# A change to a kernel

A Trainium2 kernel in Tile for eight cores. Each change is traced through the code before it is run; then its result is given, and at the end why.

## The inputs

From the reference program:

~~~python
kernel_name = 'mk_seq_postln_d1_jaxref_r8_d2a7df'
_drawn_inputs = setup_float32
def setup_float32(seed: int=0):
    np.random.seed(seed)
    _w = jnp.asarray
    def _L0_attn_setup():
        import jax, jax.numpy as jnp
        import numpy as np
        B, N, DIM = (2, 256, 128)
        H = 16
        HD = DIM // H
        key = jax.random.key(0)
        ks = jax.random.split(key, 4)
        x = jax.random.normal(ks[0], (B, N, DIM), dtype=jnp.float32)
        w_qkv = jax.random.normal(ks[1], (DIM, 3 * DIM), dtype=jnp.float32) / np.sqrt(DIM)
        w_proj = jax.random.normal(ks[2], (DIM, DIM), dtype=jnp.float32) / np.sqrt(DIM)
        b_proj = jax.random.normal(ks[3], (DIM,), dtype=jnp.float32) * 0.01
        return {'x': x, 'w_qkv': w_qkv, 'w_proj': w_proj, 'b_proj': b_proj}
    _L0_attn_in = _L0_attn_setup()
    def _L0_ffn_setup():
        import jax, jax.numpy as jnp
        import numpy as np
        D_MODEL = 128
        H_SHARED = 256
        H_ROUTED = 128
        N_EXPERTS = 8
        TOP_K = 2
        key = jax.random.key(0)
        ks = jax.random.split(key, 8)
        B, T = (2, 256)
        sc_d = 1.0 / np.sqrt(D_MODEL)
        sc_hs = 1.0 / np.sqrt(H_SHARED)
        sc_hr = 1.0 / np.sqrt(H_ROUTED)
        return {'x': jax.random.normal(ks[0], (B, T, D_MODEL), dtype=jnp.float32), 'router_w': jax.random.normal(ks[1], (N_EXPERTS, D_MODEL), dtype=jnp.float32) * sc_d, 'router_bias': jnp.zeros((N_EXPERTS,), dtype=jnp.float32), 'sw1': jax.random.normal(ks[2], (D_MODEL, H_SHARED), dtype=jnp.float32) * sc_d, 'sw3': jax.random.normal(ks[3], (D_MODEL, H_SHARED), dtype=jnp.float32) * sc_d, 'sw2': jax.random.normal(ks[4], (H_SHARED, D_MODEL), dtype=jnp.float32) * sc_hs, 'ew1': jax.random.normal(ks[5], (N_EXPERTS, D_MODEL, H_ROUTED), dtype=jnp.float32) * sc_d, 'ew2': jax.random.normal(ks[6], (N_EXPERTS, H_ROUTED, D_MODEL), dtype=jnp.float32) * sc_hr}
    _L0_ffn_in = _L0_ffn_setup()
    _d = {'L0_attn_x': _L0_attn_in['x'], 'L0_attn_w_qkv': _L0_attn_in['w_qkv'], 'L0_attn_w_proj': _L0_attn_in['w_proj'], 'L0_attn_b_proj': _L0_attn_in['b_proj'], 'L0_ffn_router_w': _L0_ffn_in['router_w'], 'L0_ffn_router_bias': _L0_ffn_in['router_bias'], 'L0_ffn_sw1': _L0_ffn_in['sw1'], 'L0_ffn_sw3': _L0_ffn_in['sw3'], 'L0_ffn_sw2': _L0_ffn_in['sw2'], 'L0_ffn_ew1': _L0_ffn_in['ew1'], 'L0_ffn_ew2': _L0_ffn_in['ew2']}
    _x0 = _d['L0_attn_x']
    _d['L0_attn_x'] = jax.random.normal(jax.random.fold_in(jax.random.key(0), 1), (8, 1024, 128), dtype=_x0.dtype)
    del _x0
    return _d
def setup_float32(seed=0):
    import zlib
    import numpy as np
    out = dict(_drawn_inputs(seed))
    spreads = {'L0_ffn_router_bias': (0.0, 0.1)}
    factors = {}
    for name, (base, spread) in spreads.items():
        noise = np.random.default_rng([zlib.crc32(name.encode()), seed]).standard_normal(out[name].shape)
        drawn = base * np.exp(spread * noise) if base else spread * noise
        out[name] = jnp.asarray(drawn.astype(out[name].dtype))
    for name, factor in factors.items():
        out[name] = (out[name] * factor).astype(out[name].dtype)
    return out
def setup_inputs():
    return {k: jnp.asarray(v).astype(jnp.bfloat16) for k, v in setup_float32(0).items()}
~~~

## The kernel

This version passes the check below.

~~~python
import concourse.tile as tile
from concourse import bass, mybir
from concourse.masks import make_identity
from concourse.kernels.custom_comms.mesh import tile_mesh_allgather_device
BF = mybir.dt.bfloat16
F32 = mybir.dt.float32
I32 = mybir.dt.int32
I16 = mybir.dt.int16
ACTF = mybir.ActivationFunctionType
OP = mybir.AluOpType
ET = mybir.EngineType
NT = 1024
H = 16
HD = 8
D = 128
E = 8
LOG2E = 1.4426950408889634
LN2 = 0.6931471805599453
QS = (HD ** -0.5) * LOG2E * 128.0
ESC = LN2 / 128.0
PA = 0.33203125
PB = 0.66796875
BLOCKS = [(0, 4), (4, 2), (6, 2)]
NDVE = [[2, 8, 8, 8], [2, 2, 2, 2], [2, 2, 2, 0]]
def input_shard_spec():
    return {"L0_attn_x": (("core_a", "core_b", "hbm"), None, None)}
def kernel(tc, ins, outs):
    nc = tc.nc
    out = outs[0]
    x = ins["L0_attn_x"]
    with (
        tc.sbuf_pool(name="const", bufs=1) as cp,
        tc.sbuf_pool(name="pp", bufs=8) as pp,
        tc.sbuf_pool(name="dp", bufs=4) as dp,
        tc.sbuf_pool(name="work", bufs=2) as wp,
        tc.psum_pool(name="psa", bufs=2) as psa,
        tc.psum_pool(name="psd", bufs=1) as psd,
        tc.psum_pool(name="pav", bufs=1) as pav,
        tc.psum_pool(name="pm", bufs=2) as pm,
        tc.tile_pool(name="dr", bufs=2, space=bass.MemoryType.DRAM) as dr,
        tc.manual_schedule(engines={ET.PE, ET.Activation}),
    ):
        X = cp.tile([128, 8, D], BF, name="X")
        xr = x[0].rearrange("(p t) c -> p t c", t=8)
        W = cp.tile([128, 384], BF, name="W")
        nc.sync.dma_start(out=X[:, 0:4, :], in_=xr[:, 0:4, :])
        nc.scalar.dma_start(out=W[:], in_=ins["L0_attn_w_qkv"][:, :])
        nc.sync.dma_start(out=X[:, 4:8, :], in_=xr[:, 4:8, :])
        rw8 = cp.tile([8, 128], BF, name="rw8")
        nc.sync.dma_start(out=rw8[:], in_=ins["L0_ffn_router_w"][:, :])
        rbias = cp.tile([128, 8], BF, name="rbias")
        nc.sync.dma_start(out=rbias[:], in_=ins["L0_ffn_router_bias"][:].unsqueeze(0).to_broadcast([128, 8]))
        bproj = cp.tile([1, D], BF, name="bproj")
        nc.sync.dma_start(out=bproj[:], in_=ins["L0_attn_b_proj"][:].unsqueeze(0))
        Wp = cp.tile([128, D], BF, name="Wp")
        nc.sync.dma_start(out=Wp[:], in_=ins["L0_attn_w_proj"][:, :])
        sw1 = cp.tile([128, 256], BF, name="sw1")
        nc.sync.dma_start(out=sw1[:], in_=ins["L0_ffn_sw1"][:, :])
        sw3 = cp.tile([128, 256], BF, name="sw3")
        nc.sync.dma_start(out=sw3[:], in_=ins["L0_ffn_sw3"][:, :])
        sw2 = cp.tile([128, 2, D], BF, name="sw2")
        nc.sync.dma_start(out=sw2[:], in_=ins["L0_ffn_sw2"].rearrange("(k p) d -> p k d", p=128))
        ew1 = cp.tile([128, E, 128], BF, name="ew1")
        nc.sync.dma_start(out=ew1[:], in_=ins["L0_ffn_ew1"].rearrange("e d h -> d e h"))
        ew2 = cp.tile([128, E, D], BF, name="ew2")
        nc.sync.dma_start(out=ew2[:], in_=ins["L0_ffn_ew2"].rearrange("e h d -> h e d"))
        ident = cp.tile([128, 128], BF, name="ident")
        make_identity(nc, ident[:])
        Wpad = cp.tile([128, 2, H, 32], BF, name="Wpad")
        nc.vector.memset(Wpad[:], 0.0)
        identf = cp.tile([128, 128], F32, name="identf")
        make_identity(nc, identf[:])
        ones1 = cp.tile([1, 128], BF, name="ones1")
        nc.vector.memset(ones1[:], 1.0)
        magic = cp.tile([128, 4], I32, name="magic")
        nc.vector.memset(magic[:], 0x5F3759DF)
        Va = cp.tile([128, 8, H, 32], BF, name="Va")
        nc.gpsimd.memset(Va[:], 1.0)
        VA = cp.tile([128, 8, H, 32], BF, name="VA")
        VB = cp.tile([128, 8, H, 32], BF, name="VB")
        nc.gpsimd.memset(VA[:], PA)
        nc.gpsimd.memset(VB[:], PB)
        xT = cp.tile([128, 8, 128], BF, name="xT")
        xTf = xT[:].rearrange("c t p -> c (t p)")
        QT = cp.tile([128, 4, NT], BF, name="QT")
        KT = cp.tile([128, 4, NT], BF, name="KT")
        def xpose(hf, eng):
            xps = pm.tile([128, 4, 128], BF, name="xps", tag="m")
            for t in range(4):
                nc.tensor.transpose(xps[:, t, :], X[:, hf * 4 + t, :], ident[:])
            if eng == "a":
                nc.scalar.copy(xT[:, hf * 4:hf * 4 + 4, :], xps[:])
            else:
                nc.vector.tensor_copy(out=xT[:, hf * 4:hf * 4 + 4, :], in_=xps[:])
        def emit_qk(g, qk, half, eng, pool=pm, tag="m"):
            p = pool.tile([128, 512], F32, name="qkps", tag=tag)
            lhs = Wpad[:, qk, 4 * g:4 * g + 4, :].rearrange("c j d -> c (j d)")
            nc.tensor.matmul(p[:], lhsT=lhs, rhs=xTf[:, half * 512:half * 512 + 512], start=True, stop=True)
            o = (QT if qk == 0 else KT)[:, g, half * 512:half * 512 + 512]
            sc = QS if qk == 0 else 1.0
            if eng == "a":
                nc.scalar.activation(out=o, in_=p[:], func=ACTF.Copy, scale=sc)
            elif qk == 0:
                nc.vector.tensor_scalar(out=o, in0=p[:], scalar1=sc, scalar2=None, op0=OP.mult)
            else:
                nc.vector.tensor_copy(out=o, in_=p[:])
        def emit_v(hf):
            vps = pm.tile([128, 4, 128], F32, name="vps", tag="m")
            for t in range(4):
                nc.tensor.matmul(vps[:, t, :], lhsT=xT[:, hf * 4 + t, :], rhs=W[:, 256:384], start=True, stop=True)
            k = slice(hf * 4, hf * 4 + 4)
            nc.vector.tensor_copy(out=Va[:, k, :, 0:8], in_=vps[:].rearrange("p t (h d) -> p t h d", h=H))
            nc.gpsimd.tensor_scalar(out=VA[:, k, :, 0:8], in0=Va[:, k, :, 0:8], scalar1=PA, scalar2=1.0, op0=OP.mult, op1=OP.mult)
            nc.gpsimd.tensor_scalar(out=VB[:, k, :, 0:8], in0=Va[:, k, :, 0:8], scalar1=PB, scalar2=1.0, op0=OP.mult, op1=OP.mult)
        O = cp.tile([128, 8, H, HD], BF, name="O")
        def rsqrt(dst, var, n):
            a = wp.tile([128, n], F32, name="rs_a")
            nc.vector.tensor_scalar(out=a[:], in0=var, scalar1=1e-5, scalar2=None, op0=OP.add)
            b = wp.tile([128, n], I32, name="rs_b")
            nc.vector.tensor_scalar(out=b[:], in0=a[:].bitcast(I32), scalar1=1, scalar2=None, op0=OP.logical_shift_right)
            nc.vector.tensor_tensor(out=dst.bitcast(I32), in0=magic[:, 0:n], in1=b[:], op=OP.subtract)
            for _ in range(2):
                c = wp.tile([128, n], F32, name="rs_c")
                nc.vector.tensor_tensor(out=c[:], in0=dst, in1=dst, op=OP.mult)
                nc.vector.scalar_tensor_tensor(out=c[:], in0=c[:], scalar=-0.5, in1=a[:], op0=OP.mult, op1=OP.mult)
                nc.vector.scalar_tensor_tensor(out=dst, in0=c[:], scalar=1.5, in1=dst, op0=OP.add, op1=OP.mult)
        def layernorm(dst, y, n):
            st = wp.tile([128, n, 6], F32, name="ln_st")
            mv = wp.tile([128, n, 2], F32, name="ln_mv")
            rs = wp.tile([128, n], F32, name="ln_rs")
            for t in range(n):
                nc.vector.bn_stats(out=st[:, t, :], in_=y[:, t, :])
            for t in range(n):
                nc.vector.bn_aggr(out=mv[:, t, :], in_=st[:, t, :])
            rsqrt(rs[:], mv[:, :, 1], n)
            for t in range(n):
                nc.vector.tensor_scalar(
                    out=dst[:, t, :], in0=y[:, t, :], scalar1=mv[:, t, 0:1], scalar2=rs[:, t:t + 1],
                    op0=OP.subtract, op1=OP.mult,
                )
        def ffn(t0, T, mode):
            N = T * 128
            ds = lambda i: bass.ts(i, 128)
            sx = str(T)
            def bank(shape, dt, name):
                return pm.tile(shape, dt, name=name, tag="m")
            atp = bank([128, T, 128], BF, "atp")
            for t in range(T):
                nc.tensor.transpose(atp[:, t, :], O[:, t0 + t, :, :].rearrange("p h d -> p (h d)"), ident[:])
            aT = wp.tile([128, T, 128], BF, name="aT" + sx)
            nc.vector.tensor_copy(out=aT[:], in_=atp[:])
            yield 2
            yp = bank([128, T, D], F32, "yp")
            for t in range(T):
                nc.tensor.matmul(yp[:, t, :], lhsT=ident[:], rhs=X[:, t0 + t, :], start=True, stop=False)
                nc.tensor.matmul(yp[:, t, :], lhsT=ones1[:], rhs=bproj[:], start=False, stop=False)
                nc.tensor.matmul(yp[:, t, :], lhsT=aT[:, t, :], rhs=Wp[:], start=False, stop=True)
            y1 = wp.tile([128, T, D], F32, name="y1" + sx, bufs=1)
            layernorm(y1, yp, T)
            yield 5
            ytp = bank([128, T, 128], F32, "ytp")
            for t in range(T):
                nc.tensor.transpose(ytp[:, t, :], y1[:, t, :], identf[:])
            yT = wp.tile([128, N], BF, name="yT" + sx, bufs=1)
            yTf = wp.tile([128, T, 128], F32, name="yTf" + sx, bufs=1)
            if mode == "tail":
                nc.scalar.copy(yT[:], ytp[:].rearrange("d t p -> d (t p)"))
                nc.vector.tensor_copy(out=yTf[:], in_=ytp[:])
            else:
                nc.vector.tensor_copy(out=yTf[:], in_=ytp[:])
                nc.gpsimd.tensor_copy(out=yT[:], in_=yTf[:].rearrange("d t p -> d (t p)"))
            yield 3
            rp = bank([128, T, E], F32, "rp")
            for t in range(T):
                nc.tensor.matmul(rp[:, t, :], lhsT=yTf[:, t, :], rhs=rwT[:], start=True, stop=True)
            yield 1
            th = wp.tile([128, T, E], F32, name="th" + sx)
            nc.scalar.activation(out=th[:], in_=rp[:], func=ACTF.Tanh, scale=0.5)
            s = wp.tile([128, T, E], F32, name="s" + sx)
            nc.vector.tensor_scalar(out=s[:], in0=th[:], scalar1=0.5, scalar2=0.5, op0=OP.mult, op1=OP.add)
            sel = wp.tile([128, T, E], F32, name="sel" + sx)
            nc.vector.tensor_tensor(out=sel[:], in0=s[:], in1=rbf[:].unsqueeze(1).to_broadcast([128, T, E]), op=OP.add)
            top = wp.tile([128, T, 8], F32, name="top" + sx)
            for t in range(T):
                nc.vector.max(out=top[:, t, :], in_=sel[:, t, :])
            nc.vector.memset(top[:, :, 2:8], -3.0e38)
            rep = wp.tile([128, T, E], F32, name="rep" + sx)
            for t in range(T):
                nc.vector.match_replace(out=rep[:, t, :], in_to_replace=top[:, t, :], in_values=sel[:, t, :], imm_value=-3.3e38)
            mask = wp.tile([128, T, E], F32, name="mask" + sx)
            nc.vector.tensor_tensor(out=mask[:], in0=rep[:], in1=sel[:], op=OP.not_equal)
            gs = wp.tile([128, T, E], F32, name="gs" + sx)
            nc.vector.tensor_tensor(out=gs[:], in0=mask[:], in1=s[:], op=OP.mult)
            den = wp.tile([128, T], F32, name="den" + sx)
            nc.vector.tensor_reduce(out=den[:], in_=gs[:], axis=mybir.AxisListType.X, op=OP.add)
            ok = wp.tile([128, T], F32, name="ok" + sx)
            nc.vector.tensor_scalar(out=ok[:], in0=den[:], scalar1=1e-9, scalar2=None, op0=OP.is_gt)
            de = wp.tile([128, T], F32, name="de" + sx)
            nc.vector.tensor_scalar(out=de[:], in0=den[:], scalar1=1e-9, scalar2=None, op0=OP.add)
            rc = wp.tile([128, T], F32, name="rc" + sx)
            nc.vector.reciprocal(out=rc[:], in_=de[:])
            nc.vector.tensor_tensor(out=rc[:], in0=rc[:], in1=ok[:], op=OP.mult)
            hh = wp.tile([128, T], F32, name="hh" + sx)
            nc.vector.tensor_scalar(out=hh[:], in0=ok[:], scalar1=-0.5, scalar2=0.5, op0=OP.mult, op1=OP.add)
            c1 = wp.tile([128, T, E], F32, name="c1" + sx)
            nc.vector.tensor_tensor(out=c1[:], in0=gs[:], in1=rc[:].unsqueeze(2).to_broadcast([128, T, E]), op=OP.mult)
            c2 = wp.tile([128, T, E], F32, name="c2" + sx)
            nc.vector.tensor_tensor(out=c2[:], in0=mask[:], in1=hh[:].unsqueeze(2).to_broadcast([128, T, E]), op=OP.mult)
            comb = wp.tile([128, T, E], BF, name="comb" + sx)
            nc.vector.tensor_tensor(out=comb[:], in0=c1[:], in1=c2[:], op=OP.add)
            SH = wp.tile([128, 2, N], BF, name="SH" + sx, bufs=1)
            def shared(k):
                ap_ = bank([128, N], F32, "ap_")
                nc.tensor.matmul(ap_[:], lhsT=sw1[:, k * 128:k * 128 + 128], rhs=yT[:], start=True, stop=True)
                bp = bank([128, N], F32, "bp")
                nc.tensor.matmul(bp[:], lhsT=sw3[:, k * 128:k * 128 + 128], rhs=yT[:], start=True, stop=True)
                yield 1
                ta = wp.tile([128, N], F32, name="ta" + sx, bufs=1)
                nc.scalar.activation(out=ta[:], in_=ap_[:], func=ACTF.Tanh, scale=0.5)
                u = wp.tile([128, N], F32, name="u" + sx, bufs=1)
                nc.vector.scalar_tensor_tensor(out=u[:], in0=ta[:], scalar=1.0, in1=ap_[:], op0=OP.add, op1=OP.mult)
                nc.vector.scalar_tensor_tensor(out=SH[:, k, :], in0=u[:], scalar=0.5, in1=bp[:], op0=OP.mult, op1=OP.mult)
                yield 3
            G = wp.tile([128, E, N], BF, name="G" + sx, bufs=1)
            GC = wp.tile([128, E, N], BF, name="GC" + sx, bufs=1)
            per = 1024 // N
            def gelu_mm(e0):
                hp = psa.tile([128, per, N], F32, name="hp" + sx, tag="s")
                for i in range(per):
                    nc.tensor.matmul(hp[:, i, :], lhsT=ew1[:, e0 + i, :], rhs=yT[:], start=True, stop=True)
                return hp
            def gelu_act(e0, hp):
                nc.scalar.activation(out=G[:, e0:e0 + per, :], in_=hp[:], func=ACTF.Gelu)
            def gelus():
                for e0 in range(0, E, per):
                    gelu_act(e0, gelu_mm(e0))
            if mode == "tail":
                yield 0
                gelus()
            for k in range(2):
                yield from shared(k)
            if mode == "tail":
                for e in range(E):
                    cb = bank([128, T, 128], F32, "cb")
                    for t in range(T):
                        nc.tensor.matmul(cb[:, t, :], lhsT=comb[:, t, e:e + 1].to_broadcast([128, 128]), rhs=ident[:], start=True, stop=True)
                    nc.vector.tensor_tensor(out=GC[:, e, :], in0=G[:, e, :], in1=cb[:].rearrange("m t p -> m (t p)"), op=OP.mult)
            else:
                ctp = bank([T * E, 128], BF, "ctp")
                nc.tensor.transpose(ctp[:], comb[:].rearrange("p t e -> p (t e)"), ident[:])
                cts = wp.tile([T * E, 128], BF, name="cts" + sx)
                nc.vector.tensor_copy(out=cts[:], in_=ctp[:])
                cbd = dr.tile([T * E, 128], BF, name="cbd" + sx)
                nc.sync.dma_start(out=cbd[:], in_=cts[:])
                cbs = wp.tile([128, T, E, 128], BF, name="cbs" + sx, bufs=1)
                nc.sync.dma_start(out=cbs[:].rearrange("q t e p -> q (t e) p"), in_=cbd[:].unsqueeze(0).to_broadcast([128, T * E, 128]))
                if mode == "late":
                    yield "late"
                else:
                    yield 6
                if mode == "late":
                    gelus()
                else:
                    for e0 in range(0, E, per):
                        inject.append((lambda e0=e0: gelu_mm(e0), lambda hp, e0=e0: gelu_act(e0, hp)))
                    yield 6
                for e in range(E):
                    eng = nc.gpsimd if e % 3 == 2 else nc.vector
                    eng.tensor_tensor(out=GC[:, e, :].rearrange("h (t p) -> h t p", t=T), in0=G[:, e, :].rearrange("h (t p) -> h t p", t=T), in1=cbs[:, :, e, :], op=OP.mult)
                yield 6
            op_ = bank([128, T, D], F32, "op_")
            for t in range(T):
                nc.tensor.matmul(op_[:, t, :], lhsT=yT[:, ds(t)], rhs=ident[:], start=True, stop=False)
                for k in range(2):
                    nc.tensor.matmul(op_[:, t, :], lhsT=SH[:, k, ds(t)], rhs=sw2[:, k, :], start=False, stop=False)
                for e in range(E):
                    nc.tensor.matmul(op_[:, t, :], lhsT=GC[:, e, ds(t)], rhs=ew2[:, e, :], start=False, stop=(e == E - 1))
            zo = wp.tile([128, T, D], BF, name="zo" + sx)
            layernorm(zo, op_, T)
            ev = wp.tile([128, 8, T * D], BF, name="ev" + sx, bufs=1)
            tile_mesh_allgather_device(
                tc, ev[:], zo[:].rearrange("p t c -> p (t c)"), "R p f -> S p R f", replica_groups=[list(range(8))])
            nc.sync.dma_start(
                out=out.rearrange("r (p t) c -> p r t c", t=8)[:, :, t0:t0 + T, :],
                in_=ev[:].rearrange("p r (t c) -> p r t c", t=T))
            yield 0
        steps = []
        for b, (t0, T) in enumerate(BLOCKS):
            r = 4 // T
            for g in range(4):
                slots = [(b, g, kg, j) for kg in range(8 // r) for j in range(4)]
                nd = NDVE[b][g]
                lim = len(slots) - 4
                dv = set()
                for i in range(nd):
                    dv.add(int((i + 0.5) * lim / nd))
                acts = [s for i, s in enumerate(slots) if i not in dv]
                dves = [(i, s) for i, s in enumerate(slots) if i in dv]
                assert len(acts) % 2 == 0
                for i in range(0, len(acts), 2):
                    pos = slots.index(acts[i + 1])
                    dd = []
                    while dves and dves[0][0] <= pos:
                        dd.append(dves.pop(0)[1])
                    steps.append(dict(b=b, g=g, acts=acts[i:i + 2], dves=dd, last=(i + 2 >= len(acts))))
                assert not dves
        NS = len(steps)
        S = {}
        def score(dst, slot):
            b, g, kg, j = slot
            t0, T = BLOCKS[b]
            r, w = 4 // T, T * 128
            R = slice(32 * j, 32 * j + 32)
            for kk in range(r):
                kt = kg * r + kk
                nc.tensor.matmul(
                    dst[:, kk * w:kk * w + w], lhsT=KT[R, g, kt * 128:kt * 128 + 128],
                    rhs=QT[R, g, t0 * 128:t0 * 128 + w], start=True, stop=True)
        def scores(i):
            t = psa.tile([128, 2, 512], F32, name="sc", tag="s")
            for u, slot in enumerate(steps[i]["acts"]):
                score(t[:, u, :], slot)
            S[i] = t
            SD[i] = []
            for slot in steps[i]["dves"]:
                td = psd.tile([128, 512], F32, name="sd", tag="d")
                score(td[:], slot)
                SD[i].append(td)
        SD = {}
        avt = {}
        cnt = {}
        def av(slot, rhs_list):
            b, g, kg, j = slot
            t0, T = BLOCKS[b]
            r, w = 4 // T, T * 128
            if (b, g) not in avt:
                avt[(b, g)] = pav.tile([128, 512], F32, name="avt", tag="av")
            A = avt[(b, g)]
            h = 4 * g + j
            for kk in range(r):
                kt = kg * r + kk
                c = cnt.get((b, g, j), 0)
                cnt[(b, g, j)] = c + 1
                for n, (V, P) in enumerate(rhs_list):
                    nc.tensor.matmul(
                        A[32 * j:32 * j + 32, 0:w], lhsT=V[:, kt, h, :], rhs=P[:, kk * w:kk * w + w],
                        start=(c == 0 and n == 0), stop=(c == 7 and n == len(rhs_list) - 1),
                        tile_position=(0, 32 * j))
        def finish_group(b, g):
            t0, T = BLOCKS[b]
            w = T * 128
            A = avt.pop((b, g))
            As = wp.tile([128, 512], BF, name="As")
            nc.vector.tensor_copy(out=As[:, 0:w], in_=A[:, 0:w])
            return As
        def finish_group2(b, g, As):
            t0, T = BLOCKS[b]
            tp = pm.tile([128, T, 4, 32], BF, name="tp", tag="m")
            for t in range(T):
                nc.tensor.transpose(tp[:, t, :, :].rearrange("p j d -> p (j d)"), As[:, t * 128:t * 128 + 128], ident[:])
            rec = wp.tile([128, T, 4, 1], F32, name="rec" + str(T))
            nc.vector.reciprocal(out=rec[:], in_=tp[:, :, :, 8:9])
            nc.vector.tensor_tensor(
                out=O[:, t0:t0 + T, 4 * g:4 * g + 4, :], in0=tp[:, :, :, 0:8],
                in1=rec[:].to_broadcast([128, T, 4, 8]), op=OP.mult)
        inject = []
        inflight = []
        nxt = [0]
        def prefetch():
            if inject:
                mm, act = inject.pop(0)
                inflight.append((None, act, mm()))
            elif nxt[0] < NS:
                scores(nxt[0])
                inflight.append((nxt[0], None, None))
                nxt[0] += 1
        xpose(0, "v")
        nc.vector.tensor_copy(
            out=Wpad[:, :, :, 0:8],
            in_=W[:, 0:256].rearrange("c (q h d) -> c q h d", q=2, h=H),
        )
        emit_qk(0, 0, 0, "v", psd, "d")
        emit_qk(0, 1, 0, "a", pav, "av")
        prefetch()
        prefetch()
        xpose(1, "v")
        emit_v(0)
        emit_qk(0, 1, 1, "v")
        pend = [lambda: emit_v(1)]
        for g in range(1, 4):
            for a in ((0, 0), (1, 0), (1, 1)):
                pend.append(lambda g=g, a=a: emit_qk(g, a[0], a[1], "v"))
        for g in range(4):
            pend.append(lambda g=g: emit_qk(g, 0, 1, "v"))
        rwT = cp.tile([128, 8], F32, name="rwT")
        rbf = cp.tile([128, 8], F32, name="rbf")
        def misc_setup():
            rwp = pm.tile([128, 8], BF, name="rwp", tag="m")
            nc.tensor.transpose(rwp[:], rw8[:], ident[0:8, 0:8])
            nc.vector.tensor_copy(out=rwT[:], in_=rwp[:])
            nc.vector.tensor_copy(out=rbf[:], in_=rbias[:])
        pend.append(misc_setup)
        avq = []
        gens = []
        wait = 0
        fin = []
        for i in range(NS):
            st = steps[i]
            while inflight[0][0] is None:
                _, act, hp = inflight.pop(0)
                act(hp)
                prefetch()
            inflight.pop(0)
            P = pp.tile([128, 2, 512], BF, name="P")
            nc.scalar.activation(out=P[:], in_=S.pop(i)[:], func=ACTF.Exp, scale=ESC)
            for u, slot in enumerate(st["acts"]):
                avq.append((i + 1, slot, [(Va, P[:, u, :])]))
            for slot, td in zip(st["dves"], SD.pop(i)):
                ib = dp.tile([128, 512], I16, name="ib")
                nc.vector.tensor_scalar(out=ib[:], in0=td[:], scalar1=16256.0, scalar2=0.0, op0=OP.add, op1=OP.max)
                mb = dp.tile([128, 512], I16, name="mb")
                nc.vector.tensor_scalar(out=mb[:], in0=ib[:], scalar1=0x7F, scalar2=0x3F80, op0=OP.bitwise_and, op1=OP.bitwise_or)
                eb = dp.tile([128, 512], I16, name="eb")
                nc.vector.tensor_scalar(out=eb[:], in0=ib[:], scalar1=0x7F80, scalar2=None, op0=OP.bitwise_and)
                em = dp.tile([128, 512], BF, name="em")
                nc.vector.tensor_tensor(out=em[:], in0=ib[:].bitcast(BF), in1=mb[:].bitcast(BF), op=OP.mult)
                avq.append((i + 4, slot, [(VA, em), (VB, eb[:].bitcast(BF))]))
            prefetch()
            if pend:
                pend.pop(0)()
            if st["last"] or i % 2 == 1:
                flush = st["last"]
                rest = []
                for item in avq:
                    if flush or item[0] <= i + 1:
                        av(item[1], item[2])
                    else:
                        rest.append(item)
                avq[:] = rest
            if st["last"]:
                fin.append((i + 2, st["b"], st["g"], finish_group(st["b"], st["g"])))
            while fin and (fin[0][0] <= i or i == NS - 1):
                _, b, g, As = fin.pop(0)
                finish_group2(b, g, As)
                if g == 3 and b < 2:
                    gens.append([i + 3, ffn(BLOCKS[b][0], BLOCKS[b][1], "mid" if b == 0 else "late")])
            if gens and gens[0][0] != "late" and gens[0][0] <= i:
                n = next(gens[0][1], None)
                if n is None:
                    gens.pop(0)
                else:
                    gens[0][0] = n if n == "late" else i + n
        for _, gen in gens:
            for _ in gen:
                pass
        for _ in ffn(BLOCKS[2][0], BLOCKS[2][1], "tail"):
            pass
~~~

## The check

Each version is built for the chip and then run in the instruction-level simulator with its race detector on. The run must end, and the outputs must be finite and agree with the reference within bounds. A version can fail by a data race, a semaphore race, a deadlock, NaN or inf, wrong values, a read of memory that it has not written, or a refusal by the build. The simulator fills memory that was never written with NaN and refuses most reads of bytes that still belong to an earlier tile. Tile gives a tile its slot at its first write; tiles of one tag take their slots in the order in which the code first writes them, while other ready work may be reordered; a deadlock over slots is found when the kernel is built.

## Change 1, to the kernel above

~~~diff
--- before.py
+++ after.py
@@ -21,7 +21,7 @@
 PA = 0.33203125
 PB = 0.66796875
 BLOCKS = [(0, 4), (4, 2), (6, 2)]
-NDVE = [[2, 8, 8, 8], [2, 2, 2, 2], [2, 2, 2, 0]]
+NDVE = [[4, 6, 6, 6], [2, 2, 2, 2], [2, 2, 2, 0]]
 def input_shard_spec():
     return {"L0_attn_x": (("core_a", "core_b", "hbm"), None, None)}
 def kernel(tc, ins, outs):
@@ -31,12 +31,12 @@
     with (
         tc.sbuf_pool(name="const", bufs=1) as cp,
         tc.sbuf_pool(name="pp", bufs=8) as pp,
-        tc.sbuf_pool(name="dp", bufs=4) as dp,
+        tc.sbuf_pool(name="dp", bufs=6) as dp,
         tc.sbuf_pool(name="work", bufs=2) as wp,
         tc.psum_pool(name="psa", bufs=2) as psa,
-        tc.psum_pool(name="psd", bufs=1) as psd,
+        tc.psum_pool(name="psd", bufs=2) as psd,
         tc.psum_pool(name="pav", bufs=1) as pav,
-        tc.psum_pool(name="pm", bufs=2) as pm,
+        tc.psum_pool(name="pm", bufs=1) as pm,
         tc.tile_pool(name="dr", bufs=2, space=bass.MemoryType.DRAM) as dr,
         tc.manual_schedule(engines={ET.PE, ET.Activation}),
     ):
@@ -66,14 +66,12 @@
         nc.sync.dma_start(out=ew2[:], in_=ins["L0_ffn_ew2"].rearrange("e h d -> h e d"))
         ident = cp.tile([128, 128], BF, name="ident")
         make_identity(nc, ident[:])
-        Wpad = cp.tile([128, 2, H, 32], BF, name="Wpad")
-        nc.vector.memset(Wpad[:], 0.0)
         identf = cp.tile([128, 128], F32, name="identf")
         make_identity(nc, identf[:])
         ones1 = cp.tile([1, 128], BF, name="ones1")
         nc.vector.memset(ones1[:], 1.0)
-        magic = cp.tile([128, 4], I32, name="magic")
-        nc.vector.memset(magic[:], 0x5F3759DF)
+        mhalf = cp.tile([128, 4], F32, name="mhalf")
+        nc.gpsimd.memset(mhalf[:], -0.5)
         Va = cp.tile([128, 8, H, 32], BF, name="Va")
         nc.gpsimd.memset(Va[:], 1.0)
         VA = cp.tile([128, 8, H, 32], BF, name="VA")
@@ -83,7 +81,13 @@
         xT = cp.tile([128, 8, 128], BF, name="xT")
         xTf = xT[:].rearrange("c t p -> c (t p)")
         QT = cp.tile([128, 4, NT], BF, name="QT")
-        KT = cp.tile([128, 4, NT], BF, name="KT")
+        Qd = cp.tile([128, NT], BF, name="Qd")
+        KT = cp.tile([128, NT], BF, name="KT")
+        hsel = cp.tile([128, 4], F32, name="hsel")
+        nc.vector.tensor_reduce(
+            out=hsel[:], in_=identf[:].rearrange("p (g j d) -> p j g d", g=4, j=4), axis=mybir.AxisListType.XY, op=OP.add)
+        qsel = cp.tile([128, 1], F32, name="qsel")
+        nc.vector.tensor_scalar(out=qsel[:], in0=hsel[:, 0:1], scalar1=QS, scalar2=None, op0=OP.mult)
         def xpose(hf, eng):
             xps = pm.tile([128, 4, 128], BF, name="xps", tag="m")
             for t in range(4):
@@ -92,18 +96,25 @@
                 nc.scalar.copy(xT[:, hf * 4:hf * 4 + 4, :], xps[:])
             else:
                 nc.vector.tensor_copy(out=xT[:, hf * 4:hf * 4 + 4, :], in_=xps[:])
-        def emit_qk(g, qk, half, eng, pool=pm, tag="m"):
+        def proj_qk(qk, half, pool, tag):
             p = pool.tile([128, 512], F32, name="qkps", tag=tag)
-            lhs = Wpad[:, qk, 4 * g:4 * g + 4, :].rearrange("c j d -> c (j d)")
-            nc.tensor.matmul(p[:], lhsT=lhs, rhs=xTf[:, half * 512:half * 512 + 512], start=True, stop=True)
-            o = (QT if qk == 0 else KT)[:, g, half * 512:half * 512 + 512]
-            sc = QS if qk == 0 else 1.0
+            nc.tensor.matmul(p[:], lhsT=W[:, qk * 128:qk * 128 + 128], rhs=xTf[:, half * 512:half * 512 + 512], start=True, stop=True)
+            return p
+        def emit_k(half, eng, pool=pm, tag="m"):
+            p = proj_qk(1, half, pool, tag)
+            o = KT[:, half * 512:half * 512 + 512]
             if eng == "a":
-                nc.scalar.activation(out=o, in_=p[:], func=ACTF.Copy, scale=sc)
-            elif qk == 0:
-                nc.vector.tensor_scalar(out=o, in0=p[:], scalar1=sc, scalar2=None, op0=OP.mult)
+                nc.scalar.copy(o, p[:])
             else:
                 nc.vector.tensor_copy(out=o, in_=p[:])
+        def emit_q(half, first, pool=pm, tag="m"):
+            p = proj_qk(0, half, pool, tag)
+            c = slice(half * 512, half * 512 + 512)
+            if first:
+                nc.vector.tensor_scalar(out=QT[:, 0, c], in0=p[:], scalar1=qsel[:], scalar2=None, op0=OP.mult)
+            nc.vector.tensor_scalar(out=Qd[:, c], in0=p[:], scalar1=QS, scalar2=None, op0=OP.mult)
+            for j in range(1 if first else 0, 4):
+                nc.gpsimd.tensor_scalar(out=QT[:, j, c], in0=Qd[:, c], scalar1=hsel[:, j:j + 1], scalar2=1.0, op0=OP.mult, op1=OP.mult)
         def emit_v(hf):
             vps = pm.tile([128, 4, 128], F32, name="vps", tag="m")
             for t in range(4):
@@ -113,17 +124,6 @@
             nc.gpsimd.tensor_scalar(out=VA[:, k, :, 0:8], in0=Va[:, k, :, 0:8], scalar1=PA, scalar2=1.0, op0=OP.mult, op1=OP.mult)
             nc.gpsimd.tensor_scalar(out=VB[:, k, :, 0:8], in0=Va[:, k, :, 0:8], scalar1=PB, scalar2=1.0, op0=OP.mult, op1=OP.mult)
         O = cp.tile([128, 8, H, HD], BF, name="O")
-        def rsqrt(dst, var, n):
-            a = wp.tile([128, n], F32, name="rs_a")
-            nc.vector.tensor_scalar(out=a[:], in0=var, scalar1=1e-5, scalar2=None, op0=OP.add)
-            b = wp.tile([128, n], I32, name="rs_b")
-            nc.vector.tensor_scalar(out=b[:], in0=a[:].bitcast(I32), scalar1=1, scalar2=None, op0=OP.logical_shift_right)
-            nc.vector.tensor_tensor(out=dst.bitcast(I32), in0=magic[:, 0:n], in1=b[:], op=OP.subtract)
-            for _ in range(2):
-                c = wp.tile([128, n], F32, name="rs_c")
-                nc.vector.tensor_tensor(out=c[:], in0=dst, in1=dst, op=OP.mult)
-                nc.vector.scalar_tensor_tensor(out=c[:], in0=c[:], scalar=-0.5, in1=a[:], op0=OP.mult, op1=OP.mult)
-                nc.vector.scalar_tensor_tensor(out=dst, in0=c[:], scalar=1.5, in1=dst, op0=OP.add, op1=OP.mult)
         def layernorm(dst, y, n):
             st = wp.tile([128, n, 6], F32, name="ln_st")
             mv = wp.tile([128, n, 2], F32, name="ln_mv")
@@ -132,18 +132,29 @@
                 nc.vector.bn_stats(out=st[:, t, :], in_=y[:, t, :])
             for t in range(n):
                 nc.vector.bn_aggr(out=mv[:, t, :], in_=st[:, t, :])
-            rsqrt(rs[:], mv[:, :, 1], n)
+            ve = wp.tile([128, n], F32, name="ln_ve")
+            nc.gpsimd.tensor_scalar(out=ve[:], in0=mv[:, :, 1], scalar1=1.0, scalar2=1e-5, op0=OP.mult, op1=OP.add)
+            nc.gpsimd.tensor_tensor(out=rs[:], in0=ve[:], in1=mhalf[:, 0:n], op=OP.pow)
             for t in range(n):
                 nc.vector.tensor_scalar(
                     out=dst[:, t, :], in0=y[:, t, :], scalar1=mv[:, t, 0:1], scalar2=rs[:, t:t + 1],
                     op0=OP.subtract, op1=OP.mult,
                 )
+        tail = [False]
+        rot = [0]
+        def newbank(shape, dt, name):
+            if not tail[0]:
+                return pm.tile(shape, dt, name=name, tag="m")
+            rot[0] += 1
+            pool, tag = [(pm, "m"), (psd, "d"), (psd, "d")][rot[0] % 3]
+            return pool.tile(shape, dt, name=name, tag=tag)
         def ffn(t0, T, mode):
             N = T * 128
             ds = lambda i: bass.ts(i, 128)
             sx = str(T)
+            sb = f"_{t0}"
             def bank(shape, dt, name):
-                return pm.tile(shape, dt, name=name, tag="m")
+                return newbank(shape, dt, name)
             atp = bank([128, T, 128], BF, "atp")
             for t in range(T):
                 nc.tensor.transpose(atp[:, t, :], O[:, t0 + t, :, :].rearrange("p h d -> p (h d)"), ident[:])
@@ -161,7 +172,7 @@
             ytp = bank([128, T, 128], F32, "ytp")
             for t in range(T):
                 nc.tensor.transpose(ytp[:, t, :], y1[:, t, :], identf[:])
-            yT = wp.tile([128, N], BF, name="yT" + sx, bufs=1)
+            yT = wp.tile([128, N], BF, name="yT" + sb, bufs=1)
             yTf = wp.tile([128, T, 128], F32, name="yTf" + sx, bufs=1)
             if mode == "tail":
                 nc.scalar.copy(yT[:], ytp[:].rearrange("d t p -> d (t p)"))
@@ -206,23 +217,24 @@
             nc.vector.tensor_tensor(out=c1[:], in0=gs[:], in1=rc[:].unsqueeze(2).to_broadcast([128, T, E]), op=OP.mult)
             c2 = wp.tile([128, T, E], F32, name="c2" + sx)
             nc.vector.tensor_tensor(out=c2[:], in0=mask[:], in1=hh[:].unsqueeze(2).to_broadcast([128, T, E]), op=OP.mult)
-            comb = wp.tile([128, T, E], BF, name="comb" + sx)
+            comb = wp.tile([128, T, E], BF, name="comb" + sb)
             nc.vector.tensor_tensor(out=comb[:], in0=c1[:], in1=c2[:], op=OP.add)
-            SH = wp.tile([128, 2, N], BF, name="SH" + sx, bufs=1)
+            SH = wp.tile([128, 2, N], BF, name="SH" + sb, bufs=1)
             def shared(k):
                 ap_ = bank([128, N], F32, "ap_")
                 nc.tensor.matmul(ap_[:], lhsT=sw1[:, k * 128:k * 128 + 128], rhs=yT[:], start=True, stop=True)
-                bp = bank([128, N], F32, "bp")
-                nc.tensor.matmul(bp[:], lhsT=sw3[:, k * 128:k * 128 + 128], rhs=yT[:], start=True, stop=True)
                 yield 1
                 ta = wp.tile([128, N], F32, name="ta" + sx, bufs=1)
                 nc.scalar.activation(out=ta[:], in_=ap_[:], func=ACTF.Tanh, scale=0.5)
                 u = wp.tile([128, N], F32, name="u" + sx, bufs=1)
                 nc.vector.scalar_tensor_tensor(out=u[:], in0=ta[:], scalar=1.0, in1=ap_[:], op0=OP.add, op1=OP.mult)
+                yield 3
+                bp = bank([128, N], F32, "bp")
+                nc.tensor.matmul(bp[:], lhsT=sw3[:, k * 128:k * 128 + 128], rhs=yT[:], start=True, stop=True)
                 nc.vector.scalar_tensor_tensor(out=SH[:, k, :], in0=u[:], scalar=0.5, in1=bp[:], op0=OP.mult, op1=OP.mult)
-                yield 3
-            G = wp.tile([128, E, N], BF, name="G" + sx, bufs=1)
-            GC = wp.tile([128, E, N], BF, name="GC" + sx, bufs=1)
+                yield 2
+            G = wp.tile([128, E, N], BF, name="G" + sb, bufs=1)
+            GC = wp.tile([128, E, N], BF, name="GC" + sb, bufs=1)
             per = 1024 // N
             def gelu_mm(e0):
                 hp = psa.tile([128, per, N], F32, name="hp" + sx, tag="s")
@@ -252,22 +264,15 @@
                 nc.vector.tensor_copy(out=cts[:], in_=ctp[:])
                 cbd = dr.tile([T * E, 128], BF, name="cbd" + sx)
                 nc.sync.dma_start(out=cbd[:], in_=cts[:])
-                cbs = wp.tile([128, T, E, 128], BF, name="cbs" + sx, bufs=1)
+                cbs = wp.tile([128, T, E, 128], BF, name="cbs" + sb, bufs=1)
                 nc.sync.dma_start(out=cbs[:].rearrange("q t e p -> q (t e) p"), in_=cbd[:].unsqueeze(0).to_broadcast([128, T * E, 128]))
-                if mode == "late":
-                    yield "late"
-                else:
-                    yield 6
-                if mode == "late":
-                    gelus()
-                else:
-                    for e0 in range(0, E, per):
-                        inject.append((lambda e0=e0: gelu_mm(e0), lambda hp, e0=e0: gelu_act(e0, hp)))
-                    yield 6
-                for e in range(E):
-                    eng = nc.gpsimd if e % 3 == 2 else nc.vector
-                    eng.tensor_tensor(out=GC[:, e, :].rearrange("h (t p) -> h t p", t=T), in0=G[:, e, :].rearrange("h (t p) -> h t p", t=T), in1=cbs[:, :, e, :], op=OP.mult)
-                yield 6
+                yield "late"
+                for e0 in range(0, E, per):
+                    gelu_act(e0, gelu_mm(e0))
+                    for e in range(e0, e0 + per):
+                        eng = nc.gpsimd if e % 2 else nc.vector
+                        eng.tensor_tensor(out=GC[:, e, :].rearrange("h (t p) -> h t p", t=T), in0=G[:, e, :].rearrange("h (t p) -> h t p", t=T), in1=cbs[:, :, e, :], op=OP.mult)
+                    yield "gelu"
             op_ = bank([128, T, D], F32, "op_")
             for t in range(T):
                 nc.tensor.matmul(op_[:, t, :], lhsT=yT[:, ds(t)], rhs=ident[:], start=True, stop=False)
@@ -275,9 +280,9 @@
                     nc.tensor.matmul(op_[:, t, :], lhsT=SH[:, k, ds(t)], rhs=sw2[:, k, :], start=False, stop=False)
                 for e in range(E):
                     nc.tensor.matmul(op_[:, t, :], lhsT=GC[:, e, ds(t)], rhs=ew2[:, e, :], start=False, stop=(e == E - 1))
-            zo = wp.tile([128, T, D], BF, name="zo" + sx)
+            zo = wp.tile([128, T, D], BF, name="zo" + sb)
             layernorm(zo, op_, T)
-            ev = wp.tile([128, 8, T * D], BF, name="ev" + sx, bufs=1)
+            ev = wp.tile([128, 8, T * D], BF, name="ev" + sb, bufs=1)
             tile_mesh_allgather_device(
                 tc, ev[:], zo[:].rearrange("p t c -> p (t c)"), "R p f -> S p R f", replica_groups=[list(range(8))])
             nc.sync.dma_start(
@@ -307,61 +312,69 @@
         NS = len(steps)
         S = {}
         def score(dst, slot):
-            b, g, kg, j = slot
+            b, j, kg, g = slot
             t0, T = BLOCKS[b]
             r, w = 4 // T, T * 128
-            R = slice(32 * j, 32 * j + 32)
+            R = slice(32 * g, 32 * g + 32)
             for kk in range(r):
                 kt = kg * r + kk
                 nc.tensor.matmul(
-                    dst[:, kk * w:kk * w + w], lhsT=KT[R, g, kt * 128:kt * 128 + 128],
-                    rhs=QT[R, g, t0 * 128:t0 * 128 + w], start=True, stop=True)
-        def scores(i):
+                    dst[:, kk * w:kk * w + w], lhsT=KT[R, kt * 128:kt * 128 + 128],
+                    rhs=QT[R, j, t0 * 128:t0 * 128 + w], start=True, stop=True)
+        def act_scores(i):
             t = psa.tile([128, 2, 512], F32, name="sc", tag="s")
             for u, slot in enumerate(steps[i]["acts"]):
                 score(t[:, u, :], slot)
-            S[i] = t
-            SD[i] = []
-            for slot in steps[i]["dves"]:
-                td = psd.tile([128, 512], F32, name="sd", tag="d")
-                score(td[:], slot)
-                SD[i].append(td)
-        SD = {}
+            return t
+        def dve_scores(slot):
+            td = psd.tile([128, 512], F32, name="sd", tag="d")
+            score(td[:], slot)
+            ib = dp.tile([128, 512], I16, name="ib")
+            nc.vector.tensor_scalar(out=ib[:], in0=td[:], scalar1=16256.0, scalar2=0.0, op0=OP.add, op1=OP.max)
+            mb = dp.tile([128, 512], I16, name="mb")
+            nc.vector.tensor_scalar(out=mb[:], in0=ib[:], scalar1=0x7F, scalar2=0x3F80, op0=OP.bitwise_and, op1=OP.bitwise_or)
+            eb = dp.tile([128, 512], I16, name="eb")
+            nc.vector.tensor_scalar(out=eb[:], in0=ib[:], scalar1=0x7F80, scalar2=None, op0=OP.bitwise_and)
+            em = dp.tile([128, 512], BF, name="em")
+            nc.vector.tensor_tensor(out=em[:], in0=ib[:].bitcast(BF), in1=mb[:].bitcast(BF), op=OP.mult)
+            return [(VA, em), (VB, eb[:].bitcast(BF))]
         avt = {}
         cnt = {}
-        def av(slot, rhs_list):
-            b, g, kg, j = slot
-            t0, T = BLOCKS[b]
-            r, w = 4 // T, T * 128
-            if (b, g) not in avt:
-                avt[(b, g)] = pav.tile([128, 512], F32, name="avt", tag="av")
-            A = avt[(b, g)]
-            h = 4 * g + j
-            for kk in range(r):
-                kt = kg * r + kk
-                c = cnt.get((b, g, j), 0)
-                cnt[(b, g, j)] = c + 1
-                for n, (V, P) in enumerate(rhs_list):
-                    nc.tensor.matmul(
-                        A[32 * j:32 * j + 32, 0:w], lhsT=V[:, kt, h, :], rhs=P[:, kk * w:kk * w + w],
-                        start=(c == 0 and n == 0), stop=(c == 7 and n == len(rhs_list) - 1),
-                        tile_position=(0, 32 * j))
-        def finish_group(b, g):
+        def avs(items):
+            byg = {}
+            for (b, j, kg, g), rhs_list in items:
+                t0, T = BLOCKS[b]
+                r, w = 4 // T, T * 128
+                if (b, j) not in avt:
+                    avt[(b, j)] = pav.tile([128, 512], F32, name="avt", tag="av")
+                for kk in range(r):
+                    c = cnt.get((b, j, g), 0)
+                    cnt[(b, j, g)] = c + 1
+                    for n, (V, P) in enumerate(rhs_list):
+                        byg.setdefault(g, []).append(
+                            (avt[(b, j)][32 * g:32 * g + 32, 0:w], V[:, kg * r + kk, 4 * g + j, :], P[:, kk * w:kk * w + w],
+                             c == 0 and n == 0, c == 7 and n == len(rhs_list) - 1, (0, 32 * g)))
+            while byg:
+                for g in sorted(byg):
+                    o, l, rr, st_, sp_, pos = byg[g].pop(0)
+                    nc.tensor.matmul(o, lhsT=l, rhs=rr, start=st_, stop=sp_, tile_position=pos)
+                byg = {g: v for g, v in byg.items() if v}
+        def finish_group(b, j):
             t0, T = BLOCKS[b]
             w = T * 128
-            A = avt.pop((b, g))
+            A = avt.pop((b, j))
             As = wp.tile([128, 512], BF, name="As")
             nc.vector.tensor_copy(out=As[:, 0:w], in_=A[:, 0:w])
             return As
-        def finish_group2(b, g, As):
+        def finish_group2(b, j, As):
             t0, T = BLOCKS[b]
-            tp = pm.tile([128, T, 4, 32], BF, name="tp", tag="m")
-            for t in range(T):
-                nc.tensor.transpose(tp[:, t, :, :].rearrange("p j d -> p (j d)"), As[:, t * 128:t * 128 + 128], ident[:])
+            tp = newbank([128, T, 4, 32], BF, "tp")
+            for t in range(T):
+                nc.tensor.transpose(tp[:, t, :, :].rearrange("p g d -> p (g d)"), As[:, t * 128:t * 128 + 128], ident[:])
             rec = wp.tile([128, T, 4, 1], F32, name="rec" + str(T))
             nc.vector.reciprocal(out=rec[:], in_=tp[:, :, :, 8:9])
             nc.vector.tensor_tensor(
-                out=O[:, t0:t0 + T, 4 * g:4 * g + 4, :], in0=tp[:, :, :, 0:8],
+                out=O[:, t0:t0 + T, :, :].rearrange("p t (g j) d -> p t j g d", j=4)[:, :, j], in0=tp[:, :, :, 0:8],
                 in1=rec[:].to_broadcast([128, T, 4, 8]), op=OP.mult)
         inject = []
         inflight = []
@@ -371,27 +384,15 @@
                 mm, act = inject.pop(0)
                 inflight.append((None, act, mm()))
             elif nxt[0] < NS:
-                scores(nxt[0])
-                inflight.append((nxt[0], None, None))
+                inflight.append((nxt[0], None, act_scores(nxt[0])))
                 nxt[0] += 1
         xpose(0, "v")
-        nc.vector.tensor_copy(
-            out=Wpad[:, :, :, 0:8],
-            in_=W[:, 0:256].rearrange("c (q h d) -> c q h d", q=2, h=H),
-        )
-        emit_qk(0, 0, 0, "v", psd, "d")
-        emit_qk(0, 1, 0, "a", pav, "av")
+        emit_q(0, True, psd, "d")
+        emit_k(0, "a", pav, "av")
         prefetch()
         prefetch()
         xpose(1, "v")
-        emit_v(0)
-        emit_qk(0, 1, 1, "v")
-        pend = [lambda: emit_v(1)]
-        for g in range(1, 4):
-            for a in ((0, 0), (1, 0), (1, 1)):
-                pend.append(lambda g=g, a=a: emit_qk(g, a[0], a[1], "v"))
-        for g in range(4):
-            pend.append(lambda g=g: emit_qk(g, 0, 1, "v"))
+        emit_k(1, "v", psd, "d")
         rwT = cp.tile([128, 8], F32, name="rwT")
         rbf = cp.tile([128, 8], F32, name="rbf")
         def misc_setup():
@@ -399,10 +400,9 @@
             nc.tensor.transpose(rwp[:], rw8[:], ident[0:8, 0:8])
             nc.vector.tensor_copy(out=rwT[:], in_=rwp[:])
             nc.vector.tensor_copy(out=rbf[:], in_=rbias[:])
-        pend.append(misc_setup)
+        pend = [(0, lambda: emit_v(0)), (3, lambda: emit_v(1)), (6, lambda: emit_q(1, False)), (9, misc_setup)]
         avq = []
         gens = []
-        wait = 0
         fin = []
         for i in range(NS):
             st = steps[i]
@@ -410,48 +410,48 @@
                 _, act, hp = inflight.pop(0)
                 act(hp)
                 prefetch()
-            inflight.pop(0)
+            _, _, sc = inflight.pop(0)
             P = pp.tile([128, 2, 512], BF, name="P")
-            nc.scalar.activation(out=P[:], in_=S.pop(i)[:], func=ACTF.Exp, scale=ESC)
+            nc.scalar.activation(out=P[:], in_=sc[:], func=ACTF.Exp, scale=ESC)
             for u, slot in enumerate(st["acts"]):
                 avq.append((i + 1, slot, [(Va, P[:, u, :])]))
-            for slot, td in zip(st["dves"], SD.pop(i)):
-                ib = dp.tile([128, 512], I16, name="ib")
-                nc.vector.tensor_scalar(out=ib[:], in0=td[:], scalar1=16256.0, scalar2=0.0, op0=OP.add, op1=OP.max)
-                mb = dp.tile([128, 512], I16, name="mb")
-                nc.vector.tensor_scalar(out=mb[:], in0=ib[:], scalar1=0x7F, scalar2=0x3F80, op0=OP.bitwise_and, op1=OP.bitwise_or)
-                eb = dp.tile([128, 512], I16, name="eb")
-                nc.vector.tensor_scalar(out=eb[:], in0=ib[:], scalar1=0x7F80, scalar2=None, op0=OP.bitwise_and)
-                em = dp.tile([128, 512], BF, name="em")
-                nc.vector.tensor_tensor(out=em[:], in0=ib[:].bitcast(BF), in1=mb[:].bitcast(BF), op=OP.mult)
-                avq.append((i + 4, slot, [(VA, em), (VB, eb[:].bitcast(BF))]))
             prefetch()
-            if pend:
-                pend.pop(0)()
-            if st["last"] or i % 2 == 1:
-                flush = st["last"]
-                rest = []
-                for item in avq:
-                    if flush or item[0] <= i + 1:
-                        av(item[1], item[2])
-                    else:
-                        rest.append(item)
-                avq[:] = rest
-            if st["last"]:
-                fin.append((i + 2, st["b"], st["g"], finish_group(st["b"], st["g"])))
+            for slot in st["dves"]:
+                avq.append((i + 4, slot, dve_scores(slot)))
+            if pend and pend[0][0] <= i:
+                pend.pop(0)[1]()
+            key = next(((it[1][0], it[1][1]) for it in avq), None)
+            held = fin and fin[-1][1:3] != key and i < fin[-1][0]
+            if not held:
+                ready = [it for it in avq if it[0] <= i and (it[1][0], it[1][1]) == key]
+                avq = [it for it in avq if not any(it is x for x in ready)]
+                if i == NS - 1:
+                    ready, avq = ready + avq, []
+                avs([(it[1], it[2]) for it in ready])
+                if ready and not any((it[1][0], it[1][1]) == key for it in avq):
+                    b, j = key
+                    if sum(cnt.get((b, j, g), 0) for g in range(4)) == 32:
+                        fin.append((i + 2, b, j, finish_group(b, j)))
             while fin and (fin[0][0] <= i or i == NS - 1):
-                _, b, g, As = fin.pop(0)
-                finish_group2(b, g, As)
-                if g == 3 and b < 2:
-                    gens.append([i + 3, ffn(BLOCKS[b][0], BLOCKS[b][1], "mid" if b == 0 else "late")])
-            if gens and gens[0][0] != "late" and gens[0][0] <= i:
-                n = next(gens[0][1], None)
-                if n is None:
-                    gens.pop(0)
-                else:
-                    gens[0][0] = n if n == "late" else i + n
-        for _, gen in gens:
+                if i == NS - 1:
+                    tail[0] = True
+                _, b, j, As = fin.pop(0)
+                finish_group2(b, j, As)
+                if j == 3 and b < 2:
+                    gens.append([i + 3, ffn(BLOCKS[b][0], BLOCKS[b][1], "late")])
+            if gens:
+                for gn in gens:
+                    if gn[0] != "late" and gn[0] <= i:
+                        n = next(gn[1])
+                        gn[0] = n if n == "late" else i + n
+                        break
+        for gn in gens:
+            while gn[0] != "late":
+                gn[0] = next(gn[1])
+        bf = ffn(BLOCKS[2][0], BLOCKS[2][1], "tail")
+        la, lb = [gn[1] for gn in gens]
+        for gen in (la, la, bf, la, bf, la, lb, bf, lb, bf, la, bf, lb):
+            next(gen, None)
+        for gen in (la, lb, bf):
             for _ in gen:
                 pass
-        for _ in ffn(BLOCKS[2][0], BLOCKS[2][1], "tail"):
-            pass
~~~

### Trace

1. Hunks in order.
- `NDVE[0]` becomes [4,6,6,6].
- Pools: `dp` 4→6, `psd` 1→2, `pm` 2→1.
- `Wpad` and `magic` go; `mhalf` arrives.
- `KT` shrinks to [128, NT]; `Qd`, `hsel`, `qsel` are added.
- `emit_qk` becomes `proj_qk`, `emit_k`, `emit_q`.
- `rsqrt` is replaced by a GpSimd `pow`.
- `newbank` rotates `pm` and `psd` in the tail.
- Many `ffn` names go from `sx` to `sb`; `bp` moves after `u`; "mid" mode disappears.
- Slots are read as (b, j, kg, g); `avs` and `held` are new, `pend` carries iterations, and the ending interleaves `la`, `lb`, `bf`.

2. PSUM space. `psa` has 2 tiles of 4 KiB, which is 4 banks; `psd` 2, `pav` 1, `pm` 1. The sum is 8, exactly the Trainium skill's PSUM page count. The largest `bank` tile, [128,4,128] F32, is 2 KiB, so one bank holds it.

3. SBUF space. Constants come to about 51 KiB, `pp` 16, `dp` 4 tags × 6 × 1 KiB = 24, the T=4 work tiles about 50, and T=2 tiles for two blocks about 40. That is some 180 KiB against 208, not close.

4. Do heads still line up? Head h = 4g+j occupies W columns 32g+8j+d. `hsel` reduces `"p (g j d) -> p j g d"` of the identity over g and d, so hsel[p,j] is 1 exactly when (p//8)%4 == j. `QT[:, j, c]` therefore keeps only rows of residue j. `score` contracts rows `32 * g` to 32g+31, where only 32g+8j..+7 are nonzero: head 4g+j. `avs` takes `V[:, kg * r + kk, 4 * g + j, :]` into rows 32g, and `finish_group2` writes O viewed as `"p t (g j) d -> p t j g d"` at j. Numerator columns 0:8 and denominator column 8 are unchanged. The mapping agrees.

5. New operands. `qsel` and `hsel` are [128,1] fp32 scalars in SBUF. GpSimd reads `Qd`, `mv`, `ve`, `mhalf`, all SBUF; no Pool operand is PSUM. `mhalf` is -0.5, so `pow` yields (var+1e-5)^-0.5 on a positive base. The Trainium skill does not say whether Pool accepts `pow` in `tensor_tensor`; this stays a small open risk. Deleted names: `magic`, `Wpad`, `emit_qk`, `SD` and `rsqrt` have no remaining use.

6. Who writes before the first reads? `emit_q(0, True)` writes QT[:,0,0:512] on VectorE and j=1..3 on GpSimd; `emit_k(0)` writes KT columns 0:512. Steps 0 and 1 use slots 0,1 and 2,4, so kt 0 and 1. `emit_k(1)` precedes the loop, before kt 4. `emit_v(0)` is emitted at i=0, and the first av is at i=1. `emit_v(1)` is at i=3; kt 4 begins with slot 16. `emit_q(1, False)` at i=6 loops j over 0..3, and block 1 starts at step 53. `misc_setup` is at i=9, long before `rwT` is needed. Every byte has its writer first.

7. Step building. Group 0, nd=4: DVE slots 3,10,17,24, 28 acts, 14 steps. Nd=6: slots 2,7,11,16,21,25, 26 acts, 13 steps. Blocks 1 and 2 with nd=2: slots 3 and 9, 7 steps; the final group has 8. NS = 53+28+29 = 110.

8. Does the `avs` queue complete groups properly? In group (0,0) the last DVE item is from step 10, ready at 14; the last act, step 13, is also ready at 14. At i=14 the count reaches 32 and `fin` gets 16. At i=15 the key is (0,1), so `held` is true; at 16 `i < fin[-1][0]` is false and items resume. For a 7-step group, the DVE item of relative step 4 is ready at 8, finishing at 8; the next group resumes at 10. Nothing accumulates. At i=109 the previous group's fin entry lay at 105, so `held` is false and `ready + avq` takes everything, giving 32.

9. Accumulation flags. `c` counts per (b,j,g); `byg` pops each g's list in order, so `start` is first and `stop` last within its quadrant. Each start clears only its own quadrant in the avt bank per the PSUM page, so interleaving different g is harmless. Scores in one bank share one g, hence one row tile.

10. Slot cycles through av: could td wait on something PE issues later? td needs an earlier `ib`, which needs `em`/`eb` slots freed by av. DVE items are produced at relative steps 1,3,4,6,8,10 and consumed four steps later, so about three are outstanding against 6. `P` has at most about five outstanding against 8. No wait points forward.

11. The single `pm` slot: which tiles live across a yield? `rp` and `ap_` only; `bp` is now consumed in the same stretch. Gen 0 runs at 59,61,66,69,70,71,74,76,77,80,82. At i=70 `finish_group2` for (1,1) writes `tp` while `rp` from 69 still awaits its Tanh, emitted later at 70. PE stops at `tp`. ACT has Exp(70), whose scores were issued at i=68, and then the Tanh; neither needs anything behind `tp`. `rp` is released and PE continues. At i=77 `ap_` from 76 meets `tp` likewise: Tanh and `u` need only `ap_`. Gen 1 starts at 87, meeting `tp` at 98 and 105 in the same way. The break in the gens loop cannot starve gen 1, as gen 0 is "late" at 82. No cycle forms.

12. The tail. Gen 1's last in-loop resume is 108; the `while` loop drives it to "late". `la` (per=2) has four "gelu" yields and then its output; `lb` (per=4) has two. The tuple gives `la` five calls, `lb` three, `bf` five: atp, yp, ytp, rp, then `yield 0`. `rp` is held while `la` builds `op_`, but rotation puts `op_` in the next of three banks and that stretch has no ACT instruction waiting on `bf`. GC for all experts is written before each `op_`. The last loops drain all three, so `bf` writes its output too.

13. Shared work tags. `yT`, `SH`, `G`, `GC`, `comb`, `zo`, `ev` carry t0, so block 1's long-lived tiles no longer share a slot with block 2's. `y1`, `yTf`, `ta`, `u` still share by T, but block 1 finishes reading them before reaching "late", ahead of `bf`. Three allgathers are now close together, in the same code order on every core, with separate `ev` and `zo`; their internals are not printed.

14. Weighing. No certain fault was found. The riskiest new access is `tp` into the single `pm` slot while `rp` or `ap_` is unread; it is closed by `yield 1` followed by the Tanh ahead of the next Exp. Residual doubts are Pool `pow` at build and the bunched allgathers. The forecast is that the version passes.

Verdict before the run: it passes the check (chance of passing: 83 in 100).

### Result

The version passed the check.

## Why change 1 passed

A near version deadlocked:

~~~text
concourse.bass_interp.DeadlockException: Deadlock detected!
Tile yT2_2096 (needed by I-2098, InstTensorCopy from kernel.py::177) is waiting for a slot of tag 'yT2' (without tag= or offset=, a tile's tag is its name) of pool 'work' (bufs=1); all of that tag's slots are held by yT2_1745.
If the tiles on a line above must be live at the same time, raise bufs= for their tag or give some of them another tag.
Core 0, ins I-2099, InstTensorCopy from kernel.py::178 deadlocked waiting for instruction I-2098, InstTensorCopy from kernel.py::177 to complete in instruction I-2099
[cut]
~~~

From that version to this one (the hunks that bear on the fault; 4 others are left out):

~~~diff
--- before.py
+++ after.py
@@ -153,4 +153,5 @@
             ds = lambda i: bass.ts(i, 128)
             sx = str(T)
+            sb = f"_{t0}"
             def bank(shape, dt, name):
                 return newbank(shape, dt, name)
@@ -172,5 +173,5 @@
             for t in range(T):
                 nc.tensor.transpose(ytp[:, t, :], y1[:, t, :], identf[:])
-            yT = wp.tile([128, N], BF, name="yT" + sx, bufs=1)
+            yT = wp.tile([128, N], BF, name="yT" + sb, bufs=1)
             yTf = wp.tile([128, T, 128], F32, name="yTf" + sx, bufs=1)
             if mode == "tail":
~~~

The easiest place to break is the tail, where block 2's `bf` runs interleaved with block 1's finished-late `lb`. Both have T=2, so under `sx` they share the one slot of tag `yT2`. The third `bf` call writes `yT`; before it, `lb` has been called only once. Block 1's `yT` is still read by the second `gelu_mm` and by `lhsT=yT[:, ds(t)]` in `op_`, which come in the second and third `lb` calls.

The near version's message names this: `yT2_2096`, needed by I-2098, waits while `yT2_1745` holds the only slot. I-2098 is the tail's `nc.scalar.copy(yT[:], ...)`. PE and Activation keep code order under `manual_schedule`, so `lb`'s next Gelu sits behind that copy on Activation, and `op_` needs that Gelu through `GC`. The holder cannot be released. I-2099, likely the `yTf` copy out of the same `ytp` bank, waits behind I-2098; the message does not say why.

In the passing version `sb = f"_{t0}"` and `name="yT" + sb` give blocks 1 and 2 the tags `yT_4` and `yT_6`, so the copy needs no release. The rule, from message and code: without `tag=` or `offset=`, a tile's tag is its name, and `bufs=1` gives one slot.

The trace in hindsight. The forecast was right. Step 13 decided it: block 1's long-lived tiles, `yT` among them, "no longer share a slot with block 2's". It did not trace the cycle, and step 14 ranked the `pm` slot for `tp` above it, which was the lesser risk beside the near version's deadlock. Recounted: 53+28+29 = 110 steps, 8 PSUM banks, gen 0 at 59 to 82, tail calls 5, 3 and 5; all agree. No step that bears on the result is false; step 5 is loose on one detail, since `hsel` is a [128, 4] tile of which one column at a time serves as a [128,1] scalar. Step 5's `pow` doubt and step 13's allgathers, whose internals are left out, were open guesses; the pass settles both for the build and simulator only, and a chip was not run.

To carry over. When a change holds one block's work open while a later block of the same shape starts, list each tile of tag `bufs=1` that both write, and compare the first block's last reader with the second's first write in the in-order queues of PE and Activation.
